# A change to a kernel

A Trainium2 kernel in raw Bass. Each change is traced through the code before it is run; then its result is given, and at the end why.

## The inputs

From the reference program:

~~~python
kernel_name = 'mk_sandwich_d1_jaxref_r4_68f5f3'
_drawn_inputs = setup_inputs
def setup_inputs(seed: int=0):
    np.random.seed(seed)
    _w = jnp.asarray
    def _L0_attn_setup():
        import jax, jax.numpy as jnp
        import numpy as np
        import math
        B, S, E, H = (4, 512, 256, 16)
        HD = E // H
        key = jax.random.key(seed)
        k1, k2, k3 = jax.random.split(key, 3)
        Q = jax.random.normal(k1, (B, S, E), dtype=jnp.float32)
        W_packed = jax.random.normal(k2, (E, 3 * E), dtype=jnp.float32) * (1.0 / math.sqrt(E))
        b_packed = jnp.zeros((3 * E,), dtype=jnp.float32)
        W_out = jax.random.normal(k3, (E, E), dtype=jnp.float32) * (1.0 / math.sqrt(E))
        b_out = jnp.zeros((E,), dtype=jnp.float32)
        return {'Q': Q, 'W_packed': W_packed, 'b_packed': b_packed, 'W_out': W_out, 'b_out': b_out}
    _L0_attn_in = _L0_attn_setup()
    def _L0_ffn_setup():
        import jax, jax.numpy as jnp
        import numpy as np
        B, M, D = (4, 512, 256)
        N, P = (64, 32)
        key = jax.random.key(seed)
        k1, k2, k3, k4 = jax.random.split(key, 4)
        x = jax.random.normal(k1, (B, M, D), dtype=jnp.float32)
        phi = jax.random.normal(k2, (D, N, P), dtype=jnp.float32) * (1.0 / np.sqrt(D))
        W = jax.random.normal(k3, (N, D, D), dtype=jnp.float32) * (1.0 / np.sqrt(D))
        b = jax.random.normal(k4, (N, D), dtype=jnp.float32) * 0.01
        return {'x': x, 'phi': phi, 'W': W, 'b': b}
    _L0_ffn_in = _L0_ffn_setup()
    _d = {'L0_attn_Q': _L0_attn_in['Q'], 'L0_attn_W_packed': _L0_attn_in['W_packed'], 'L0_attn_b_packed': _L0_attn_in['b_packed'], 'L0_attn_W_out': _L0_attn_in['W_out'], 'L0_attn_b_out': _L0_attn_in['b_out'], 'L0_ffn_phi': _L0_ffn_in['phi'], 'L0_ffn_W': _L0_ffn_in['W'], 'L0_ffn_b': _L0_ffn_in['b']}
    _x0 = _d['L0_attn_Q']
    _d['L0_attn_Q'] = jax.random.normal(jax.random.fold_in(jax.random.key(seed), 1), (8, 1024, 256), dtype=_x0.dtype)
    del _x0
    return _d
def setup_inputs(seed=0):
    import zlib
    import numpy as np
    out = dict(_drawn_inputs(seed))
    spreads = {'L0_attn_b_packed': (0.0, 0.1), 'L0_attn_b_out': (0.0, 0.1)}
    factors = {}
    for name, (base, spread) in spreads.items():
        noise = np.random.default_rng([zlib.crc32(name.encode()), seed]).standard_normal(out[name].shape)
        drawn = base * np.exp(spread * noise) if base else spread * noise
        out[name] = jnp.asarray(drawn.astype(out[name].dtype))
    for name, factor in factors.items():
        out[name] = (out[name] * factor).astype(out[name].dtype)
    return out
~~~

## The kernel

This version passes the check below. Parts that the changes do not touch are left out, as marked.

~~~python
# ... lines 1 to 4 stand in the diff
BF16 = mybir.dt.bfloat16
F32R = mybir.dt.float32r
ACT = mybir.ActivationFunctionType
ALU = mybir.AluOpType
AX = mybir.AxisListType
P = 128
HALF = 512
EPS = 1e-5
NEG = -3.0e38
HEADS, HD, QUAD = 16, 16, 4
NQUAD = HEADS // QUAD
Q_PART = (0, 0, 1, 1, 0, 2)
K_PART = (0, 1, 0, 1, 2, 0)
SCORE_ROWS = HD * len(Q_PART)
SHIFT_ROWS = 3
STAT = 6
ONE = 1
class Place:
    def __init__(self, nc, prefix):
        self.nc, self.prefix, self.stack, self.all_sems = nc, prefix, ExitStack(), []
    def __enter__(self):
        return self
    def __exit__(self, *exc):
        return self.stack.__exit__(*exc)
    def sb(self, name, shape, dt=F32):
        return self.stack.enter_context(self.nc.sbuf_tensor(f"{self.prefix}_{name}", shape, dt))
    def ps(self, name, shape, dt=F32):
        return self.stack.enter_context(self.nc.psum_tensor(f"{self.prefix}_{name}", shape, dt))
    def sem(self, name):
        s = self.stack.enter_context(self.nc.semaphore(f"{self.prefix}_{name}"))
        self.all_sems.append(s)
        return s
    def sems(self, name, n):
        return [self.sem(f"{name}{i}") for i in range(n)]
    def start_sems(self):
        with self.nc.Block() as block:
            @block.sync
            def _(sp):
                for s in self.all_sems:
                    sp.sem_inc(s, ONE)
class Steps:
    def __init__(self, eng, sem, base, per_body=None):
        self.eng, self.sem, self.base, self.n, self.per_body = eng, sem, base, 0, per_body
    def done(self, ins):
# ... lines 49 to 51 left out
    def wait(self):
        self.eng.wait_ge(self.sem, ONE + self.base + self.n)
# ... lines 54 to 57 left out
def load_constants(nc, place, ident, identb, mask):
    made = place.sem("made")
    place.start_sems()
    with nc.Block() as block:
        @block.gpsimd
        def _(pool):
            pool.memset(ident[:, :], 0.0).then_inc(made, 1)
            pool.memset(mask[:, :], 0.0).then_inc(made, 1)
# ... lines 66 to 71 left out
            pool.tensor_copy(identb[:, :], ident[:, :]).then_inc(made, 1)
            pool.wait_ge(made, ONE + 5)
class Moments:
    STEPS = 6
    def __init__(self, place, name, tiles, sign=1):
        self.sign = sign
        self.stats = place.sb(f"{name}_stats", [P, tiles, STAT])
        self.mean2, self.diff, self.dev, self.square = (place.sb(f"{name}_{n}", [P, tiles]) for n in ("mean2", "diff", "dev", "square"))
        self.mean, self.ve = place.sb(f"{name}_mean", [P, tiles]), place.sb(f"{name}_ve", [P, tiles])
    def of(self, dve, step, rows, columns):
        st = self.stats
        for i, t in enumerate(rows):
            step.done(dve.bn_stats(st[:, i, :], t))
        step.wait()
        step.done(dve.tensor_tensor(self.mean2[:, :], st[:, :, 1], st[:, :, 4], ALU.add))
        step.done(dve.tensor_tensor(self.diff[:, :], st[:, :, 1], st[:, :, 4], ALU.subtract))
        step.done(dve.tensor_tensor(self.dev[:, :], st[:, :, 2], st[:, :, 5], ALU.add))
        step.wait()
        step.done(dve.scalar_tensor_tensor(out=self.square[:, :], in0=self.diff[:, :], scalar=columns / 4, in1=self.diff[:, :],
                                           op0=ALU.mult, op1=ALU.mult))
        step.done(dve.tensor_scalar(self.mean[:, :], self.mean2[:, :], 0.5 * self.sign, None, ALU.mult))
        step.wait()
        step.done(dve.tensor_tensor(self.dev[:, :], self.dev[:, :], self.square[:, :], ALU.add))
        step.wait()
        return dve.tensor_scalar(self.ve[:, :], self.dev[:, :], 1.0 / columns, EPS, ALU.mult, ALU.add)
def rounds(eng, body, total, per, extra=0):
    for u in range(total - per):
        body(u, u % per, u // per)
    for j in range(per + extra):
        body(total - per + j, j, total // per - 1)
def at_least(u, n):
# ... lines 103 to 109 stand in the diff
    QKT = 2 * E // P
    NBUF = 4
    with Place(nc, "qkv") as place:
        sb, ps, sem, sems = place.sb, place.ps, place.sem, place.sems
        w = sb("w", [P, ET, 3 * E])
        b_qk = sb("b_qk", [P, QKT])
# ... lines 116 to 120 left out
        moments = [Moments(place, f"x{k}", NT) for k in range(2)]
        rstd = [sb(f"rstd{k}", [P, NT]) for k in range(2)]
        qk = [sb(f"qk{c}", [P, HALF]) for c in range(QKT)]
        rest = [sb(f"rest{c}", [P, HALF]) for c in range(QKT)]
        parts = [[sb(f"parts{k}{c}", [P, 3, HALF], BF16) for c in range(QKT)] for k in range(2)]
        v_ones = [sb(f"v_ones{k}", [P, NT, HEADS, 2 * HD]) for k in range(2)]
        turned = [ps(f"turned{t}", [P, HALF]) for t in range(ET)]
        qk_ps = [ps(f"qk_ps{c}", [P, HALF]) for c in range(QKT)]
# ... lines 129 to 131 left out
        x_ready = sems("x_ready", NBUF)
        ve_ready, rstd_ready, xn_ready = sem("ve_ready"), sem("rstd_ready"), sem("xn_ready")
# ... lines 134 to 136 left out
        parts_stored = sems("parts_stored", 2)
        v_ps_ready, v_ready = sem("v_ps_ready"), sem("v_ready")
        v_stored = sems("v_stored", 2)
# ... lines 140 to 142 left out
        place.start_sems()
        with nc.Block() as block:
            @block.sync
            def _(sp):
                def load(i, j):
                    i, j = i + j // NBUF, j % NBUF
                    sp.dma_start(xs[j][:, :, :], x[bass.ds(i * (NBUF // HALVES) + j // HALVES, 1),
                                                   j % HALVES * HALF:(j % HALVES + 1) * HALF, :].rearrange("o (t p) e -> p (o t) e", p=P)
                                 ).then_inc(x_ready[j], 16)
                load(0, 0)
                sp.dma_start(w[:, :, :], w_packed.rearrange("(t p) n -> p t n", p=P)).then_inc(w_ready, 16)
                sp.dma_start(b_qk[:, :], b_packed[0:2 * E].rearrange("(t p) -> p t", p=P),
# ... lines 155 to 160 stand in the diff
                    k = j % 2
                    if is_unit(u + AHEAD, UNITS):
                        if at_least(u, 1):
                            sp.wait_ge(xn_ready, ONE + u)
                        load(i, j + AHEAD)
                    columns = u * HALF if isinstance(u, int) else sp.snap(u * HALF)
                    for c in range(QKT):
                        sp.wait_ge(part2_ready, ONE + QKT * u + c + 1)
                        sp.dma_start(parts_out[:, c * P:(c + 1) * P, bass.ds(columns, HALF)].rearrange("i p n -> p i n"),
                                     parts[k][c][:, :, :]).then_inc(parts_stored[k], 16)
                    sp.wait_ge(v_ready, ONE + 2 * u + 2)
# ... lines 172 to 177 stand in the diff
                    sp.wait_ge(v_stored[k], ONE + 16 * (UNITS // 2))
            @block.gpsimd
            def _(pool):
                pool.memset(minus_half[:, :], -0.5).then_inc(const_ready, 1)
                pool.memset(v_ones[0][:, :, :, :], 1.0).then_inc(const_ready, 1)
                pool.memset(v_ones[1][:, :, :, :], 1.0).then_inc(const_ready, 1)
                pool.wait_ge(const_ready, ONE + 3)
                def root(u, k):
                    pool.wait_ge(ve_ready, ONE + u + 1)
# ... lines 187 to 192 stand in the diff
                        if c == 1 and (is_unit(u + 2, UNITS)):
                            root(u + 2, k)
                        pool.wait_ge(part1_ready, ONE + QKT * u + c + 1)
                        pool.tensor_tensor(parts[k][c][:, 2, :], rest[c][:, :], parts[k][c][:, 1, :], ALU.subtract).then_inc(part2_ready, 1)
                rounds(pool, body, UNITS, NBUF)
            @block.vector
            def _(dve):
# ... lines 200 to 206 left out
                def normalise(u, j):
                    k = j % 2
                    dve.wait_ge(rstd_ready, ONE + u + 1)
# ... lines 210 to 220 left out
                def body(u, j, i):
# ... lines 222 to 224 left out
                    for c in range(QKT):
                        dve.wait_ge(part0_ready, ONE + QKT * u + c + 1)
                        if at_least(u, 1):
                            dve.wait_ge(part2_ready, ONE + QKT * u - QKT + c + 1)
                        dve.tensor_tensor(rest[c][:, :], qk[c][:, :], parts[k][c][:, 0, :], ALU.subtract).then_inc(rest_ready, 1)
                        dve.wait_ge(rest_ready, ONE + QKT * u + c + 1)
                        dve.tensor_copy(parts[k][c][:, 1, :], rest[c][:, :]).then_inc(part1_ready, 1)
                        if more and c == 2:
                            normalise(u + 2, j + 2)
                    if at_least(u, 2):
                        dve.wait_ge(v_stored[k], ONE + 16 * stored_before(i, j))
                    for t in range(NT):
                        if t % 2 == 0:
                            dve.wait_ge(v_ps_ready, ONE + 2 * u + t // 2 + 1)
                        ins = dve.tensor_tensor(v_ones[k][:, t, :, 0:HD],
# ... lines 240 to 245 left out
            def _(act):
# ... lines 247 to 255 left out
                def body(u, j, i):
                    k = j % 2
                    for c in range(QKT):
                        act.wait_ge(qk_ps_ready, ONE + QKT * u + c + 1)
                        if at_least(u, 1):
                            act.wait_ge(rest_ready, ONE + QKT * u - QKT + c + 1)
                        act.activation(qk[c][:, :], qk_ps[c][:, :], ACT.Identity, bias=b_qk[:, c:c + 1]).then_inc(qk_ready, 1)
                        if c == 0 and at_least(u, 2):
                            act.wait_ge(parts_stored[k], ONE + 16 * QKT * stored_before(i, j))
                        act.wait_ge(qk_ready, ONE + QKT * u + c + 1)
                        act.activation(parts[k][c][:, 0, :], qk[c][:, :], ACT.Copy).then_inc(part0_ready, 1)
# ... lines 267 to 270 left out
            def _(pe):
                def turn(u, k):
# ... lines 273 to 275 left out
                    for e in range(ET):
                        for t in range(NT):
                            ins = pe.transpose(turned[e][:, t * P:(t + 1) * P], xn[k][:, t, e * P:(e + 1) * P], ident[:, :])
# ... lines 279 to 281 left out
                def body(u, j, i):
                    k = j % 2
                    pe.wait_ge(xnT_ready, ONE + u + 1)
                    for c in range(QKT):
                        if at_least(u, 1):
                            pe.wait_ge(qk_ready, ONE + QKT * u - QKT + c + 1)
# ... lines 288 to 293 left out
                    for t in range(NT):
                        if t % 2 == 0 and at_least(u, 1):
                            pe.wait_ge(v_ready, ONE + 2 * u - 2 + t // 2 + 1)
                        for e in range(ET):
                            ins = pe.matmul(v_ps[t // 2][:, t % 2, :], xnT[k][:, e, t * P:(t + 1) * P], w[:, e, 2 * E:3 * E],
                                            start=(e == 0), stop=(e == ET - 1))
# ... lines 300 to 315 stand in the diff
        gate = sb("gate", [1, 2])
        NPROB = 4
        probs = [sb(f"probs{i}", [P, QUAD, HALF]) for i in range(NPROB)]
        o_sb = sb("o_sb", [P, 2, HALF])
        den, inverse = sb("den", [P, P]), sb("inverse", [P, P])
        QT = S // P
        mx = sb("mx", [P, QUAD, QT])
        neg = sb("neg", [P, QUAD * QT])
        neg_rest = sb("neg_rest", [P, QUAD * QT])
        shift = sb("shift", [P, SHIFT_ROWS, QUAD * QT], BF16)
        shift_T = sb("shift_T", [SHIFT_ROWS * QUAD * QT, P], BF16)
        row_ps = [ps(f"row_ps{i}", [P, HALF]) for i in range(NROW)]
# ... lines 328 to 337 stand in the diff
        o_out = sem("o_out")
        o_stored = sem("o_stored")
        den_ready, inverse_made, inverse_stored = sem("den_ready"), sem("inverse_made"), sem("inverse_stored")
        shift_ready = sem("shift_ready")
# ... lines 342 to 355 stand in the diff
        NB = len(blocks)
        COLS = NB * QUAD // NCOL
        BLKS = NB // NPROB
        def wait_exp(eng, q, k):
            n = k * QUAD + QUAD - 1
            eng.wait_ge(col_used[n % NCOL], ONE + COLS * q + n // NCOL + 1)
        PV_LAG = 3
        ORDER = [((0, k), k - PV_LAG) for k in range(PV_LAG, NB)] + [((1, k), NB - PV_LAG + k) for k in range(PV_LAG)]
        def block_columns(k):
# ... lines 365 to 370 stand in the diff
                for h in range(QUAD):
                    at += block_columns(k)[2]
# ... lines 373 to 380 stand in the diff
        def gates_before(k):
            return sum(block_columns(j)[3] for j in range(k))
        GATES = gates_before(NB)
        MASKED = [masked_before(NB + i) for i in range(NPROB)]
        def use(q, u):
            return RING * q + u // NROW
        def turn_use(q):
            if isinstance(q, int) and q == B * NQUAD - 1:
                return use(q + 1, 0)
            return use(q + 1, TURN_AT)
        def quad_loop(eng, body):
# ... lines 392 to 416 stand in the diff
                                 shift_T[:, :]).then_inc(shift_loaded[g], 16)
                def store(q, g, b):
# ... lines 419 to 426 stand in the diff
                    sp.dma_start(den[:, :], out_T[b].rearrange("(h r) (c n) -> h r c n", r=2 * HD, n=P)[:, HD, :, :]).then_inc(den_ready, 16)
                def store_inverse(b):
                    sp.wait_ge(inverse_made, ONE + b + 1)
                    sp.dma_start(inverse_out[b].rearrange("h (c n) -> (h c) n", n=P), inverse[:, :]).then_inc(inverse_stored, 16)
                def body(b, g, two, three):
                    q = b * NQUAD + g
# ... lines 433 to 436 left out
                    if three:
                        load(q + 3, (g + 3) % NQUAD, b + (g + 3) // NQUAD)
                    if not (b == B - 1 and g == NQUAD - 1):
                        load_shift(q + 1, (g + 1) % NQUAD)
                    store(q, g, b)
                quad_loop(sp, body)
                load_den(B - 1)
                store_inverse(B - 1)
# ... lines 445 to 452 stand in the diff
                    q = b * NQUAD + g
                    for k in range(NB):
                        _, first, width, diagonal = block_columns(k)
                        i = k % NPROB
                        if diagonal:
                            pool.wait_ge(gate_open, ONE + 1 + GATES * q + gates_before(k))
                            wait_exp(pool, q, k)
                            pool.tensor_tensor(gate[:, 1:2], gate[:, 0:1], gate[:, 0:1], ALU.add).then_inc(gate_open, 1)
                            pool.affine_select(out=probs[i][:, :, 0:P], in_=probs[i][:, :, 0:P], compare_op=ALU.is_ge, fill=0.0,
                                               base=0, pattern=[[0, QUAD], [1, P]], channel_multiplier=-1).then_inc(probs_masked[i], 1)
                quad_loop(pool, body)
            @block.scalar
            def _(act):
                def exponentials(q, k):
                    _, first, width, diagonal = block_columns(k)
                    i = k % NPROB
                    act.wait_ge(probs_used[i], ONE + BLKS * q + k // NPROB)
                    for h in range(QUAD):
                        n = k * QUAD + h
                        slot = n % NCOL
                        act.wait_ge(col_ready[slot], ONE + COLS * q + n // NCOL + 1)
                        ins = act.activation(probs[i][:, h, 0:width], col_ps[slot][:, 0:width], ACT.Exp, scale=float(HD) ** -0.5)
                        ins.then_inc(col_used[slot], 1)
                def evacuate(q, n):
                    k = (KT, NB)[n] - 1
# ... lines 478 to 486 stand in the diff
                    q = b * NQUAD + g
                    for (ahead, k), kv in ORDER:
                        if not ahead or two or g == NQUAD - 2:
                            exponentials(q + ahead, k)
                        if kv == KT - 1:
# ... lines 492 to 495 left out
            def _(dve):
                def reduce_unit(q, u, before):
                    qt, h, k0, n = units[u]
                    slot = u % NROW
                    out = mx[:, h, qt:qt + 1]
                    dve.wait_ge(row_ready[slot], ONE + use(q, u) + 1)
                    if k0 + n < (qt + 1) * P:
                        ins = dve.tensor_reduce(out, row_ps[slot][:, 0:n], AX.X, ALU.max)
                    else:
                        if not (isinstance(q, int) and q == 0 and u < NROW):
                            dve.wait_ge(row_used[slot], ONE + use(q, u))
                        ins = dve.tensor_tensor_reduce(masked_rows[slot][:, 0:n], row_ps[slot][:, 0:n], wide_mask[:, S - n:S], 1.0,
# ... lines 508 to 515 left out
                def invert(b):
# ... lines 517 to 519 left out
                    dve.reciprocal(inverse[:, :], den[:, :]).then_inc(inverse_made, 1)
                def split_maxima(q):
                    for i in range(NROW):
                        dve.wait_ge(row_used[i], ONE + use(q, NU - NROW + i) + 1)
                    step = Steps(dve, dve_step, q * DVE_QUAD, DVE_QUAD)
                    mxf = flat(mx[:, :, :])
                    step.done(dve.tensor_scalar(shift[:, 0, :], mxf, -1.0, None, ALU.mult))
                    step.done(dve.tensor_scalar(neg[:, :], mxf, -1.0, None, ALU.mult))
                    step.wait()
                    step.done(dve.tensor_tensor(neg_rest[:, :], neg[:, :], shift[:, 0, :], ALU.subtract))
                    step.wait()
                    step.done(dve.tensor_copy(shift[:, 1, :], neg_rest[:, :]))
# ... lines 532 to 539 stand in the diff
                for u in range(NU):
                    reduce_unit(1, u, (0, 0))
                split_maxima(1)
                def body(b, g, two, three):
                    q = b * NQUAD + g
# ... lines 545 to 547 left out
                    if two:
                        for u in range(NU):
                            reduce_unit(q + 2, u, before)
                        split_maxima(q + 2)
                    elif g == NQUAD - 2:
# ... lines 553 to 557 left out
            def _(pe):
                def row_unit(q, g, u):
                    qt, h, k0, width = units[u]
                    slot = u % NROW
                    pe.wait_ge(row_used[slot], ONE + use(q, u))
                    ins = pe.matmul(row_ps[slot][:, 0:width], q_rows[g][0:SCORE_ROWS, h, qt * P:(qt + 1) * P],
                                    k_rows[g][0:SCORE_ROWS, h, k0:k0 + width], start=True, stop=True)
                    if u == TURN_AT and not (isinstance(q, int) and q == 0):
                        ins = turn(q - 1)
                    ins.then_inc(row_ready[slot], 1)
# ... lines 568 to 576 stand in the diff
                    slot = n % NCOL
                    pe.wait_ge(col_used[slot], ONE + COLS * q + n // NCOL)
                    pe.matmul(col_ps[slot][:, 0:width], k_rows[g][0:SCORE_ROWS + SHIFT_ROWS, h, kt * P:(kt + 1) * P],
                              q_rows[g][0:SCORE_ROWS + SHIFT_ROWS, h, q0:q0 + width], start=True, stop=True
                              ).then_inc(col_ready[slot], 1)
                def pv(q, g, b, k):
                    c, kt = blocks[k]
                    _, first, width, diagonal = block_columns(k)
                    i = k % NPROB
                    if k == 0:
                        pe.wait_ge(v_loaded[g], ONE + 16 * b + 16)
# ... lines 588 to 593 left out
                    last = kt == (KT - 1 if c else KT // 2 - 1)
                    for h in range(QUAD):
                        ins = pe.matmul(o_ps[h * HPAD:(h + 1) * HPAD, first:HALF], v_ones[g][:, kt, h * HPAD:(h + 1) * HPAD],
                                        probs[i][:, h, 0:width], start=(kt == 0), stop=last, skip_group_check=True)
# ... lines 598 to 607 stand in the diff
                            turn(q + 1).then_inc(row_ready[0], 1)
                        for h in range(QUAD):
                            if not ahead:
                                scores(q, g, k, h)
                            elif two or g == NQUAD - 2:
# ... lines 613 to 630 stand in the diff
                quad_loop(pe, body)
def close_attention(nc, x, att_T, w_out, b_out, ident, inverse_in, x1_out, res, phi):
    B, S, E = x.shape
    HALVES, NT, ET = S // HALF, HALF // P, E // P
    UNITS = B * HALVES
    TB = E // HD // ET
    BIAS = 3
    xfT, xf, phi_sb = res
    with Place(nc, "close") as place:
        sb, ps, sem, sems = place.sb, place.ps, place.sem, place.sems
        NBUF = 3
# ... lines 642 to 646 left out
        ones = sb("ones", [BIAS, P], BF16)
# ... lines 648 to 659 left out
        num_ready, x_ready = sems("num_ready", NBUF), sems("x_ready", NBUF)
        att_ready = sem("att_ready")
        h_ready = sem("h_ready")
        ve_ready, rstd_ready, start_ready = sems("ve_ready", 2), sems("rstd_ready", 2), sems("start_ready", 2)
        hn_ready, x1_ready, xf_ready = sem("hn_ready"), sem("x1_ready"), sem("xf_ready")
        turned_ready, xfT_ready = sem("turned_ready"), sem("xfT_ready")
        x1_stored = sems("x1_stored", NBUF)
        dve_step = sem("dve_step")
        STEPS = NT + Moments.STEPS
        place.start_sems()
        with nc.Block() as block:
            @block.sync
            def _(sp):
                def rows_of(u):
                    return slice(u // HALVES, u // HALVES + 1), slice(u % HALVES * HALF, (u % HALVES + 1) * HALF)
                def tokens(a, u):
                    b, n = rows_of(u)
                    return a[b, n, :].rearrange("o (t p) e -> p (o t) e", p=P)
                def load_num(u):
                    b, n = rows_of(u)
                    k = u % NBUF
                    rows = att_T[b, :, n].rearrange("o (t h r) n -> (o t) h r n", t=ET, r=2 * HD)
# ... lines 682 to 684 left out
                    for t in range(ET):
                        sp.dma_start(num[k][:, t, :], rows[t, :, 0:HD, :]).then_inc(num_ready[k], 16)
                        sp.dma_start(inv[k][:, t, :], inverses[t].unsqueeze(1).to_broadcast([TB, HD, HALF])).then_inc(num_ready[k], 16)
                def load_x(u):
# ... lines 689 to 691 left out
                    sp.dma_start(xs[k][:, :, :], tokens(x, u)).then_inc(x_ready[k], 16)
                def store(u):
                    sp.wait_ge(x1_ready, ONE + u + 1)
                    sp.dma_start(tokens(x1_out, u), x1[u % NBUF][:, :, :]).then_inc(x1_stored[u % NBUF], 16)
# ... lines 696 to 717 left out
            def _(pool):
                pool.memset(minus_half[:, :], -0.5).then_inc(const_ready, 1)
                pool.memset(ones[:, :], 1.0).then_inc(const_ready, 1)
# ... lines 721 to 725 left out
                def root(i, u):
# ... lines 727 to 730 left out
                    pool.tensor_tensor(rstd[i][k][:, :], moments[i][k].ve[:, :], minus_half[:, :], ALU.pow).then_inc(rstd_ready[i], 1)
                    pool.wait_ge(rstd_ready[i], ONE + u + 1)
# ... lines 733 to 743 left out
            def _(dve):
# ... lines 745 to 753 left out
                def stats(i, u, step):
                    k = u % 2
                    if i == 0:
                        dve.wait_ge(h_ready, ONE + u + 1)
                        rows = [h_ps[k][:, t, :] for t in range(NT)]
                    else:
                        dve.wait_ge(x1_ready, ONE + u + 1)
                        rows = [x1[u % NBUF][:, t, :] for t in range(NT)]
                    if u >= 2:
                        dve.wait_ge(start_ready[i], ONE + u - 1)
                    moments[i][k].of(dve, step, rows, E).then_inc(ve_ready[i], 1)
# ... lines 765 to 834 left out
def dispatch_and_experts(nc, res, x, phi, w_exp, b_exp, ident, y_out, logits_out):
    B, S, E = x.shape
    _, NEXP, SLOTS = phi.shape
    ET, MT = E // P, S // P
    CHUNKS = NEXP * SLOTS // P
    PER = P // SLOTS
    SIDES = B * SLOTS // P
    SIDE = B // SIDES
    xfT, xf, phi_sb, row_max = res
    with Place(nc, "disp") as place:
        sb, ps, sem, sems = place.sb, place.ps, place.sem, place.sems
        NPROB = 4
# ... lines 847 to 849 left out
        inverse = [sb(f"inverse{i}", [P, P]) for i in range(2)]
# ... lines 851 to 859 left out
        ring_ready, ring_used = sems("ring_ready", 2), sems("ring_used", 2)
# ... lines 861 to 867 left out
        logits_stored = sems("logits_stored", 2)
        dve_step = sem("dve_step")
        STORES, LOADS = PER * SIDES, 2
        USES = ([("L", 0), ("L", 2), ("L", 3), ("L", 4), ("L", 6)],
                [("L", 1), ("Y", 1), ("Y", 0), ("L", 5), ("L", 7)])
        def use(c, what, i):
            slot = next(r for r in range(2) if (what, i) in USES[r])
            seen, at = USES[slot], c if what == "L" else c + 1
# ... lines 876 to 885 left out
        place.start_sems()
        with nc.Block() as block:
            @block.sync
            def _(sp):
                def load_experts(c):
                    sp.dma_start(w_sb[:, :, :, :].rearrange("p x t e -> p (x t) e"),
                                 w_exp[bass.ds(c * PER, PER), :, :].rearrange("x (t p) e -> p (x t) e", p=P)).then_inc(w_ready, 16)
                    sp.dma_start(bias[:, :, :].rearrange("p x e -> p (x e)"),
                                 b_exp[bass.ds(c * PER, PER), :].rearrange("x e -> (x e)").partition_broadcast(P)).then_inc(w_ready, 16)
# ... lines 895 to 920 left out
            def _(dve):
                PER_CHUNK = 3 * MT
                buf = lambda t: probs[t % NPROB][:, :, :]
                def logits(c, t, step):
# ... lines 925 to 929 left out
                    if not (isinstance(c, int) and c == 0 and t < NPROB):
                        dve.wait_ge(slots_ready, ONE + n - NPROB + 1)
# ... lines 932 to 937 left out
                def sums(c, t, step):
# ... lines 939 to 945 left out
                    dve.reciprocal(inverse[t % 2][:, :], total[:, :]).then_inc(inverse_ready, 1)
                def add_bias(c, j):
# ... lines 948 to 951 left out
                    two = slice(j * PER // 2, (j + 1) * PER // 2)
# ... lines 953 to 966 left out
                def last():
# ... lines 968 to 971 left out
            def _(act):
# ... lines 973 to 977 left out
                def keep(c, t):
# ... lines 979 to 982 left out
                    act.activation(kept[t % 2][:, :, :], ring[slot][:, :, :], ACT.Copy).then_inc(ring_used[slot], 1)
                def body(c, before):
                    for t in range(MT):
                        act.wait_ge(shifted, ONE + MT * c + t + 1)
                        act.activation(probs[t % NPROB][:, :, :], probs[t % NPROB][:, :, :], ACT.Exp).then_inc(exp_ready, 1)
# ... lines 988 to 990 left out
                def last():
# ... lines 992 to 994 left out
            def _(pool):
                def body(c, before):
                    for t in range(MT):
                        n = MT * c + t
                        pool.wait_ge(inverse_ready, ONE + n + 1)
                        pool.tensor_tensor(probs[t % NPROB][:, :, :], probs[t % NPROB][:, :, :],
                                           inverse[t % 2][:, :].unsqueeze(1).to_broadcast([P, B, P]), ALU.mult).then_inc(probs_ready, 1)
# ... lines 1002 to 1004 left out
            def _(pe):
# ... lines 1006 to 1055 left out
                def last():
# ... lines 1057 to 1061 left out
def combine(nc, logits, row_max, y_in, x1, ident, out):
    B, CHUNKS, _, E = y_in.shape
    S = x1.shape[1]
    MT, HALVES, NT = S // P, S // HALF, HALF // P
    TILES, UNITS = B * MT, B * HALVES
    SIDES = 2
    SIDE = CHUNKS // SIDES
    GROUP = 4
    GROUPS = CHUNKS // GROUP
    NROW = 4
    with Place(nc, "comb") as place:
        sb, ps, sem, sems = place.sb, place.ps, place.sem, place.sems
        neg = sb("neg", [P, MT, B])
        rows = [sb(f"rows{i}", [P, CHUNKS, P]) for i in range(NROW)]
        total = sb("total", [P, NROW])
        inverse = sb("inverse", [P, NROW])
# ... lines 1078 to 1090 left out
        rows_ready = sems("rows_ready", NROW)
        exp_ready, inverse_ready = sem("exp_ready"), sem("inverse_ready")
        turned_ready, hi_ready, lo_ready, used = (sem(n) for n in ("turned_ready", "hi_ready", "lo_ready", "used"))
        y_ready = sems("y_ready", 2)
        y_hi_ready, y_split = sem("y_hi_ready"), sem("y_split")
        x1_ready, o_stored = sems("x1_ready", HALVES), sems("o_stored", HALVES)
        half_ready, h_ready = sem("half_ready"), sem("h_ready")
        ve_ready, rstd_ready, hn_ready, out_ready = sem("ve_ready"), sem("rstd_ready"), sem("hn_ready"), sem("out_ready")
# ... lines 1099 to 1103 left out
        place.start_sems()
        with nc.Block() as block:
            @block.sync
            def _(sp):
                def load_rows(b, t):
# ... lines 1109 to 1114 left out
                    sp.dma_start(rows[t % NROW][:, :, :].rearrange("p c n -> p (c n)"),
                                 logits[bass.ds(b, 1), t * P:(t + 1) * P, :].rearrange("o p n -> (o p) n")).then_inc(rows_ready[t % NROW], 16)
# ... lines 1117 to 1123 left out
                def tokens(a, b, s):
                    return a[bass.ds(b, 1), s * HALF:(s + 1) * HALF, :].rearrange("o (t p) e -> p (o t) e", p=P)
                def load_x1(b, s):
                    if at_least(b, 1):
                        sp.wait_ge(out_ready, ONE + HALVES * b - HALVES + s + 1)
                    sp.dma_start(x1_sb[s][:, :, :], tokens(x1, b, s)).then_inc(x1_ready[s], 16)
                def store(b, s):
                    sp.wait_ge(out_ready, ONE + HALVES * b + s + 1)
                    sp.dma_start(tokens(out, b, s), h[s][:, :, :]).then_inc(o_stored[s], 16)
# ... lines 1133 to 1158 left out
            def _(act):
# ... lines 1160 to 1170 left out
                def high(b, t, s):
                    m = SIDES * (MT * b + t) + s
                    act.wait_ge(turned_ready, ONE + m + 1)
                    if not (isinstance(b, int) and b == 0 and t == 0):
                        act.wait_ge(used, ONE + m - SIDES + 1)
                    act.activation(hi[s][:, :, :], turned[s][:, :, :], ACT.Copy).then_inc(hi_ready, 1)
                def quotient(b, t):
# ... lines 1178 to 1183 left out
                    act.wait_ge(used, ONE + SIDES * n + SIDES)
# ... lines 1185 to 1201 left out
            def _(pool):
                pool.memset(minus_half[:, :], -0.5).then_inc(const_ready, 1)
                pool.wait_ge(const_ready, ONE + 1)
                with pool.Fori(0, B) as b:
                    for s in range(HALVES):
                        u = b * HALVES + s
                        pool.wait_ge(ve_ready, ONE + u + 1)
                        pool.tensor_tensor(rstd[:, :], ve[:, :], minus_half[:, :], ALU.pow).then_inc(rstd_ready, 1)
# ... lines 1210 to 1213 left out
            def _(dve):
                def split_y(b, g, k):
# ... lines 1216 to 1219 left out
                    if at_least(b, 2):
                        dve.wait_ge(used, ONE + SIDES * MT * (b - 1))
                    part = lambda i: y_both[k][:, g * GROUP:(g + 1) * GROUP, i, :]
                    dve.tensor_copy(part(0), y_raw[g % 2][:, :, :]).then_inc(y_hi_ready, 1)
                    dve.wait_ge(y_hi_ready, ONE + r + 1)
                    dve.tensor_tensor(part(1), y_raw[g % 2][:, :, :], part(0).bitcast(F32), ALU.subtract).then_inc(y_split, 1)
                def add_low(b, t):
# ... lines 1227 to 1232 left out
                    part = h[t // NT][:, t % NT, :]
                    dve.scalar_tensor_tensor(out=part, in0=o_ps[t % 2][:, E:2 * E], scalar=inverse[:, t % NROW:t % NROW + 1], in1=part,
                                             op0=ALU.mult, op1=ALU.add).then_inc(h_ready, 1)
                def invert(b, t):
# ... lines 1237 to 1240 left out
                    dve.reciprocal(inverse[:, k:k + 1], total[:, k:k + 1]).then_inc(inverse_ready, 1)
# ... lines 1242 to 1252 left out
                def normalise(u, s):
                    dve.wait_ge(rstd_ready, ONE + u + 1)
# ... lines 1255 to 1280 left out
            def _(pe):
# ... lines 1282 to 1294 left out
                def products(b, t, s, k):
# ... lines 1296 to 1301 left out
                    for c in range(SIDE):
                        at = s * SIDE + c
# ... lines 1304 to 1307 left out
                    ins.then_inc(used, 1)
# ... lines 1309 to 1316 left out
def block_kernel(nc, x, w_packed, b_packed, w_out, b_out, phi, w_exp, b_exp, out):
    B, S, E = x.shape
    scratch = lambda name, shape, dt=F32: nc.dram_tensor(name, shape, dt).ap()
    parts = scratch("parts", (3, 2 * E, B * S), BF16)
    v_ones = scratch("v_ones", (B, P, S // P, 2 * E))
    att_T = scratch("att_T", (B, 2 * E, S))
    x1 = scratch("x1", (B, S, E))
    inverse = scratch("inverse", (B, HEADS, S))
    logits = scratch("logits", (B, S, phi.shape[1] * phi.shape[2]))
    y = scratch("y", (B, phi.shape[1] * phi.shape[2] // P, P, E))
    with Place(nc, "all") as place:
        ident = place.sb("ident", [P, P])
        identb = place.sb("identb", [P, P], BF16)
# ... lines 1330 to 1337 stand in the diff
            phi_sb = moe.sb("phi", [P, E // P, phi.shape[1] * phi.shape[2]])
            xf_sb = moe.sb("xf", [P, B * S // P, E])
            close_attention(nc, x, att_T, w_out, b_out, ident, inverse, x1, (xfT_sb, xf_sb, phi_sb), phi)
            dispatch_and_experts(nc, (xfT_sb, xf_sb, phi_sb, row_max), x, phi, w_exp, b_exp, ident, y, logits)
        combine(nc, logits, row_max, y, x1, ident, out)
_INS = ["L0_attn_Q", "L0_attn_W_packed", "L0_attn_b_packed", "L0_attn_W_out", "L0_attn_b_out", "L0_ffn_phi", "L0_ffn_W", "L0_ffn_b"]
def kernel(**inputs):
    import numpy as _np
    import concourse.bacc as _bacc
    from concourse.bass_utils import run_bass_kernel_spmd as _run
    nc = _bacc.Bacc("TRN2", target_bir_lowering=False, num_devices=1)
    arrays, args = {}, []
    for name in _INS:
        a = _np.ascontiguousarray(inputs[name])
        arrays[f"in_{name}_dram"] = a
        args.append(nc.dram_tensor(f"in_{name}_dram", a.shape, mybir.dt.from_np(a.dtype), kind="ExternalInput").ap())
    out = nc.dram_tensor("out_0_dram", inputs["L0_attn_Q"].shape, F32, kind="ExternalOutput").ap()
# ... lines 1355 to 1357 left out
~~~

## The check

Each version is built for the chip and then run in the instruction-level simulator with its race detector on. The run must end, and the outputs must be finite and agree with the reference within bounds. A version can fail by a data race, a semaphore race, a deadlock, NaN or inf, wrong values, a read of memory that it has not written, or a refusal by the build. The simulator fills memory that was never written with NaN and refuses most reads of bytes that still belong to an earlier tile. The race detector takes semaphore waits and drains, with what follows from them, as order. Queue order serves between TensorE's matmuls and transposes, except in the row-tile case below; on another engine it does not order a compute instruction's write after an earlier compute instruction's read, whatever the distance. It also counts as data races, when nothing orders them, two engines on one PSUM bank and 32-partition quadrant, reads included; two matmuls from different row tiles of one tiling mode into one bank and quadrant; and two Pool instructions in which different Q7 cores both read or both write the same 16 partitions, the cores being counted from each operand's start partition. A wait on an engine's compute instruction covers its earlier compute instructions. Most reads of SBUF or PSUM bytes last written under another tensor's name are refused, padding included.

## Change 1, to the kernel above

~~~diff
--- before.py
+++ after.py
@@ -1,4 +1,5 @@
 from contextlib import ExitStack
+from itertools import accumulate
 import concourse.bass as bass
 from concourse import mybir
 F32 = mybir.dt.float32
@@ -103,7 +104,26 @@
     return not isinstance(u, int) or u >= n
 def is_unit(u, units):
     return not isinstance(u, int) or 0 <= u < units
-def project_qkv(nc, x, w_packed, b_packed, ident, parts_out, v_out):
+class Heads:
+    TWO_ONES = 1 + 0x3F80 / 2 ** 23
+    def __init__(self, place, parts, v):
+        B, _, KT, VCOLS = v.shape
+        self.parts, self.v, self.S, self.VW = parts, v, KT * P, VCOLS // NQUAD
+        self.q_rows = [place.sb(f"q{g}", [P, QUAD, self.S], BF16) for g in range(NQUAD)]
+        self.k_rows = [place.sb(f"k{g}", [P, QUAD, self.S], BF16) for g in range(NQUAD)]
+        self.v_ones = [place.sb(f"v{g}", [P, KT, self.VW]) for g in range(NQUAD)]
+        self.loaded, self.v_loaded = place.sems("loaded", NQUAD), place.sems("v_loaded", NQUAD)
+        self.ones_ready = place.sem("ones_ready")
+    def load(self, sp, g, b):
+        tokens = slice(b * self.S, (b + 1) * self.S)
+        for rows, parts, base in ((self.q_rows[g], Q_PART, 0), (self.k_rows[g], K_PART, HEADS * HD)):
+            for i, part in enumerate(parts):
+                src = self.parts[part, base + g * QUAD * HD:base + (g + 1) * QUAD * HD, tokens]
+                sp.dma_start(rows[i * HD:(i + 1) * HD, :, :], src.rearrange("(h r) n -> r h n", r=HD)).then_inc(self.loaded[g], 16)
+        sp.dma_start(self.v_ones[g][:, :, :], self.v[b, :, :, g * self.VW:(g + 1) * self.VW]).then_inc(self.v_loaded[g], 16)
+    def ones(self, pool, g):
+        pool.memset(self.k_rows[g][SCORE_ROWS:P, :, :].rearrange("p h n -> p (h n)").bitcast(F32), self.TWO_ONES).then_inc(self.ones_ready, 1)
+def project_qkv(nc, x, w_packed, b_packed, ident, parts_out, v_out, heads):
     B, S, E = x.shape
     HALVES, NT, ET = S // HALF, HALF // P, E // P
     UNITS = B * HALVES
@@ -155,6 +175,7 @@
                              allow_slow_non_contiguous=True).then_inc(w_ready, 16)
                 sp.dma_start(b_v[:, :], b_packed[2 * E:3 * E].partition_broadcast(P)).then_inc(w_ready, 16)
                 AHEAD = NBUF - 1
+                EARLY = (4, 6, 8)
                 for j in range(1, AHEAD):
                     load(0, j)
                 def body(u, j, i):
@@ -172,6 +193,12 @@
                     sp.dma_start(v_out[bass.ds(i * (NBUF // HALVES) + j // HALVES, 1), :, j % HALVES * NT:(j % HALVES + 1) * NT, :]
                                  .rearrange("o p t n -> (o p) t n"),
                                  v_ones[k][:, :, :, :].rearrange("p t h d -> p t (h d)")).then_inc(v_stored[k], 16)
+                    if u in EARLY:
+                        if u == EARLY[0]:
+                            for i in range(2):
+                                sp.wait_ge(parts_stored[i], ONE + 16 * QKT)
+                                sp.wait_ge(v_stored[i], ONE + 16)
+                        heads.load(sp, EARLY.index(u), 0)
                 rounds(sp, body, UNITS, NBUF)
                 for k in range(2):
                     sp.wait_ge(parts_stored[k], ONE + 16 * QKT * (UNITS // 2))
@@ -187,6 +214,10 @@
                     pool.tensor_tensor(rstd[k][:, :], moments[k].ve[:, :], minus_half[:, :], ALU.pow).then_inc(rstd_ready, 1)
                 for k in range(2):
                     root(k, k)
+                pool.wait_ge(rstd_ready, ONE + 2)
+                for g in range(NQUAD):
+                    heads.ones(pool, g)
+                    pool.wait_ge(heads.ones_ready, ONE + g + 1)
                 def body(u, j, i):
                     k = j % 2
                     for c in range(QKT):
@@ -300,16 +331,13 @@
                         if t % 2:
                             ins.then_inc(v_ps_ready, 1)
                 rounds(pe, body, UNITS, NBUF)
-def attend(nc, parts_in, v_in, identb, mask, out_T, inverse_out):
-    B, _, KT, _ = v_in.shape
+def attend(nc, heads, identb, mask, out_T, inverse_out):
+    B, _, KT, _ = heads.v.shape
     S = KT * P
     HPAD = 2 * HD
-    VW = QUAD * HPAD
+    q_rows, k_rows, v_ones, loaded, v_loaded = heads.q_rows, heads.k_rows, heads.v_ones, heads.loaded, heads.v_loaded
     with Place(nc, "att") as place:
         sb, ps, sem, sems = place.sb, place.ps, place.sem, place.sems
-        q_rows = [sb(f"q{g}", [P, QUAD, S], BF16) for g in range(NQUAD)]
-        k_rows = [sb(f"k{g}", [P, QUAD, S], BF16) for g in range(NQUAD)]
-        v_ones = [sb(f"v{g}", [P, KT, VW]) for g in range(NQUAD)]
         wide_mask = sb("wide_mask", [P, S], BF16)
         NROW = 4
         masked_rows = [sb(f"masked_rows{i}", [P, HALF], BF16) for i in range(NROW)]
@@ -328,10 +356,8 @@
         NCOL = 3
         col_ps = [ps(f"col_ps{i}", [P, HALF]) for i in range(NCOL)]
         o_ps = ps("o_ps", [P, HALF])
-        loaded = sems("loaded", NQUAD)
-        v_loaded = sems("v_loaded", NQUAD)
         shift_loaded = sems("shift_loaded", NQUAD)
-        ones_ready, ones_copied, gate_open = sem("ones_ready"), sem("ones_copied"), sem("gate_open")
+        mask_ready, gate_open = sem("mask_ready"), sem("gate_open")
         row_ready, row_used = sems("row_ready", NROW), sems("row_used", NROW)
         col_ready, col_used = sems("col_ready", NCOL), sems("col_used", NCOL)
         probs_masked, probs_used = sems("probs_masked", NPROB), sems("probs_used", NPROB)
@@ -342,14 +368,14 @@
         dve_step = sem("dve_step")
         DVE_QUAD = 4
         units = []
-        for qt in reversed(range(QT)):
+        for qt in (QT - 2, QT - 1, *reversed(range(QT - 2))):
             n = (qt + 1) * P
             units += [(qt, h, 0, min(n, HALF)) for h in range(QUAD)]
             if n > HALF:
                 units += [(qt, h, HALF, n - HALF) for h in range(QUAD)]
         NU = len(units)
         RING = NU // NROW
-        TURN_AT = 12
+        TURN_AT = 4
         TURNED = (slice(0, SHIFT_ROWS * QUAD * QT), slice(HALF - P // 2, HALF))
         assert NROW == QUAD and NU % NROW == 0 and TURN_AT % NROW == 0 and units[TURN_AT][3] <= HALF - P // 2
         blocks = [(1, kt) for kt in range(KT)] + [(0, kt) for kt in range(KT // 2)]
@@ -365,6 +391,7 @@
             c, kt = blocks[k]
             first = max(0, kt * P - c * HALF)
             return c * HALF + first, first, HALF - first, kt * P >= c * HALF
+        START, CATCH_UP = 20, 56
         def paced_rows():
             marks, at = [], 0
             for (_, k), kv in ORDER:
@@ -373,8 +400,16 @@
                     marks.append(at)
                 at += QUAD * block_columns(kv)[2]
             columns = [width + 32 for _, _, _, width in units]
-            out = [sum(1 for n in range(NU) if sum(columns[:n]) + columns[n] / 2 <= sum(columns) * m / at) for m in marks]
-            out[-1] = NU
+            ends = list(accumulate(columns * B * NQUAD))
+            middle = lambda n: ends[n] - columns[n % NU] / 2
+            done, out = NU + START, []
+            for q in range(B * NQUAD):
+                until = min(done + CATCH_UP, NU * (q + 3), NU * B * NQUAD)
+                first, last = ends[done - 1], ends[until - 1]
+                out.append([done + sum(1 for n in range(done, until) if middle(n) - first <= (last - first) * m / at) for m in marks])
+                out[-1][-1] = until
+                done = until
+            assert done == NU * B * NQUAD
             return out
         def masked_before(k):
             return sum(block_columns(j)[3] for j in range(k) if j % NPROB == k % NPROB)
@@ -392,25 +427,13 @@
             for b in range(B):
                 for g in range(NQUAD):
                     body(b, g, b < B - 1 or g < NQUAD - 2, b < B - 1 or g < NQUAD - 3)
-        TWO_ONES = 1 + 0x3F80 / 2 ** 23
-        def ones_rows(g):
-            return k_rows[g][SCORE_ROWS:P, :, :].rearrange("p h n -> p (h n)").bitcast(F32)
         place.start_sems()
         with nc.Block() as block:
             @block.sync
             def _(sp):
-                def load(q, g, b, used=True):
-                    tokens = bass.ds(b * S if isinstance(b, int) else sp.snap(b * S), S)
-                    if used:
-                        sp.wait_ge(probs_used[NPROB - 1], ONE + BLKS * (q - 3))
-                    for rows, parts, base in ((q_rows[g], Q_PART, 0), (k_rows[g], K_PART, HEADS * HD)):
-                        for i, part in enumerate(parts):
-                            src = parts_in[part, base + g * QUAD * HD:base + (g + 1) * QUAD * HD, tokens]
-                            sp.dma_start(rows[i * HD:(i + 1) * HD, :, :],
-                                         src.rearrange("(h r) n -> r h n", r=HD)).then_inc(loaded[g], 16)
-                    sp.dma_start(v_ones[g][:, :, :],
-                                 v_in[bass.ds(b, 1), :, :, g * VW:(g + 1) * VW].rearrange("o p t n -> (o p) t n")
-                                 ).then_inc(v_loaded[g], 16)
+                def load(q, g, b):
+                    sp.wait_ge(probs_used[NPROB - 1], ONE + BLKS * (q - 3))
+                    heads.load(sp, g, b)
                 def load_shift(q, g):
                     sp.wait_ge(row_used[0], ONE + turn_use(q) + 1)
                     sp.dma_start(q_rows[g][SCORE_ROWS:SCORE_ROWS + SHIFT_ROWS, :, :],
@@ -419,8 +442,6 @@
                     sp.wait_ge(o_out, ONE + 2 * q + 2)
                     sp.dma_start(out_T.rearrange("b r n -> (b r) n")[bass.ds(q * P, P), :], flat(o_sb[:, :, :])
                                  ).then_inc(o_stored, 16)
-                for g in range(3):
-                    load(g, g, 0, used=False)
                 load_shift(0, 0)
                 def load_den(b):
                     sp.wait_ge(o_stored, ONE + 16 * NQUAD * (b + 1))
@@ -445,8 +466,8 @@
                 sp.wait_ge(inverse_stored, ONE + 16 * B)
             @block.gpsimd
             def _(pool):
-                pool.memset(wide_mask[:, 0:S - P], 0.0).then_inc(ones_ready, 1)
-                pool.tensor_copy(wide_mask[:, S - P:S], mask[:, :]).then_inc(ones_ready, 1)
+                pool.memset(wide_mask[:, 0:S - P], 0.0).then_inc(mask_ready, 1)
+                pool.tensor_copy(wide_mask[:, S - P:S], mask[:, :]).then_inc(mask_ready, 1)
                 pool.memset(gate[:, :], 0.0).then_inc(gate_open, 1)
                 pool.wait_ge(gate_open, ONE + 1)
                 def body(b, g, two, three):
@@ -478,9 +499,6 @@
                     act.wait_ge(probs_used[k % NPROB], ONE + BLKS * q + k // NPROB + 1)
                     act.wait_ge(o_stored, ONE + 16 * q)
                     act.activation(o_sb[:, 1 - n, :], o_ps[:, :], ACT.Copy).then_inc(o_out, 1)
-                act.wait_ge(ones_ready, ONE + 3)
-                for g in range(1, NQUAD):
-                    act.activation(ones_rows(g), ones_rows(0), ACT.Copy).then_inc(ones_copied, 1)
                 for k in range(PV_LAG):
                     exponentials(0, k)
                 def body(b, g, two, three):
@@ -532,8 +550,7 @@
                     step.wait()
                     step.end()
                     dve.tensor_tensor(shift[:, 2, :], neg_rest[:, :], shift[:, 1, :], ALU.subtract).then_inc(shift_ready, 1)
-                dve.memset(ones_rows(0), TWO_ONES).then_inc(ones_ready, 1)
-                dve.wait_ge(ones_ready, ONE + 3)
+                dve.wait_ge(mask_ready, ONE + 2)
                 for u in range(NU):
                     reduce_unit(0, u, None)
                 split_maxima(0)
@@ -568,9 +585,12 @@
                 def turn(q):
                     pe.wait_ge(shift_ready, ONE + q + 1)
                     return pe.transpose(row_ps[0][TURNED].bitcast(BF16), shift[:, :, :].rearrange("p a b -> p (a b)"), identb[:, :])
-                def rows_until(q, g, done, until):
+                def rows_until(done, until):
                     for n in range(done, until):
-                        row_unit(q, g, n)
+                        q, u = n // NU, n % NU
+                        if u == 0:
+                            pe.wait_ge(loaded[q % NQUAD], ONE + 16 * 12 * (q // NQUAD + 1))
+                        row_unit(q, q % NQUAD, u)
                 def scores(q, g, k, h):
                     q0, _, width, _ = block_columns(k)
                     kt, n = blocks[k][1], k * QUAD + h
@@ -598,10 +618,7 @@
                     ins.then_inc(probs_used[i], 1)
                 def body(b, g, two, three):
                     q = b * NQUAD + g
-                    g2, b2 = (g + 2) % NQUAD, b + (g + 2) // NQUAD
-                    if two:
-                        pe.wait_ge(loaded[g2], ONE + 16 * 12 * (b2 + 1))
-                    done = 0
+                    done = PACE[q - 1][-1] if q else NU + START
                     for n, ((ahead, k), kv) in enumerate(ORDER):
                         if not two and g == NQUAD - 2 and n == 0:
                             pe.wait_ge(row_used[0], ONE + turn_use(q + 1))
@@ -613,18 +630,12 @@
                                 if k == 0 and h == 0:
                                     pe.wait_ge(shift_loaded[(g + 1) % NQUAD], ONE + 16 * (b + (g + 1) // NQUAD + 1))
                                 scores(q + 1, (g + 1) % NQUAD, k, h)
-                            if two:
-                                rows_until(q + 2, g2, done, PACE[n * QUAD + h])
-                                done = PACE[n * QUAD + h]
+                            rows_until(done, PACE[q][n * QUAD + h])
+                            done = PACE[q][n * QUAD + h]
                         pv(q, g, b, kv)
-                    assert not two or done == NU
                 PACE = paced_rows()
-                pe.wait_ge(ones_ready, ONE + 3)
-                for g in range(2):
-                    pe.wait_ge(loaded[g], ONE + 16 * 12)
-                    rows_until(g, g, 0, NU)
+                rows_until(0, NU + START)
                 pe.wait_ge(shift_loaded[0], ONE + 16)
-                pe.wait_ge(ones_copied, ONE + NQUAD - 1)
                 for k in range(PV_LAG):
                     for h in range(QUAD):
                         scores(0, 0, k, h)
@@ -1330,8 +1341,11 @@
         with Place(nc, "mask") as m:
             mask = m.sb("mask", [P, P])
             load_constants(nc, place, ident, identb, mask)
-            project_qkv(nc, x, w_packed, b_packed, ident, parts, v_ones)
-            attend(nc, parts, v_ones, identb, mask, att_T, inverse)
+            with Place(nc, "heads") as h:
+                heads = Heads(h, parts, v_ones)
+                h.start_sems()
+                project_qkv(nc, x, w_packed, b_packed, ident, parts, v_ones, heads)
+                attend(nc, heads, identb, mask, att_T, inverse)
         row_max = place.sb("row_max", [P, S // P, B])
         with Place(nc, "moe") as moe:
             xfT_sb = moe.sb("xfT", [P, E // P, B * S])
~~~

### Trace

1. Hunks in order.
   - `accumulate` is imported.
   - `Heads` takes over q/k/v tiles, `loaded`, `v_loaded` and `ones_ready`, plus the loading and ones code.
   - SP in `project_qkv` issues `heads.load` at u = 4, 6, 8. Pool there writes the ones rows of all four `k_rows`.
   - `attend` loses those tiles and gets `mask_ready`. The `units` order becomes qt 6, 7, 5..0. `TURN_AT` goes from 12 to 4.
   - `paced_rows` paces across quads with START 20 and CATCH_UP 56.
   - Removed: the first three loads on SP, ACT's `ones_copied` copies, DVE's memset, and PE's waits on `ones_ready` and `ones_copied`. PE's `loaded` wait moves into `rows_until`.
   - `block_kernel` opens a "heads" place around both phases.

2. Space during `project_qkv`. Per partition, q is 4 x 4·1024·2 = 32 KiB, k is the same, and v is 4 x 8·128·4 = 16 KiB, so 80 KiB. The visible projection tiles are w 6, qk 8, rest 8, parts 24 and v_ones 16. The xs, xn and xnT lines are left out; their use implies about 16, 8 and 8. The sum is near 175 KiB against about 208 usable. In `attend` the same tiles exist as before. Space is not close.

3. Do the early loads read DRAM that is already written? Batch 0 is tokens 0..1023, which are units 0 and 1. `heads.load` reads `parts[..., 0:1024]` and `v[0]`. SP waits `parts_stored[i] >= ONE + 64` (QKT = 4) and `v_stored[i] >= ONE + 16` for both i. These are the units' four parts stores and one v store each, so the bytes have landed. Loads at u = 6 and 8 follow on the same queue after those waits. Stores of later units go to columns 1024 and up, which are disjoint.

4. Could unit 2's stores fill the count of 64 while unit 0's are still in flight? The Trainium skill's page on DMA warns of exactly this for two DMAs sharing one semaphore. Here ACT at u = 2, c = 0 waits `parts_stored[k]` before rewriting parts. SP's unit 2 store needs `part2_ready`, which descends from that write. `v_stored` is held likewise by DVE's `if at_least(u, 2)` wait before `v_ones[k]`. `stored_before` is left out, but its uses imply 1 there. Different increments cannot meet the wait.

5. `for i in range(2)` rebinds the body's `i`, but its last use, in the `v_out` slice, precedes the loop. `rounds` passes Python ints, so `u in EARLY` is true at 4, 6 and 8.

6. Pool ones. The memset covers partitions 96..127, 2048 fp32 words; 1 + 0x3F80/2^23 has bits 0x3F803F80, two bf16 ones. An operand starting at 96 maps its cores differently from one starting at 0, so neighbours matter. Before it stands `pool.wait_ge(rstd_ready, ONE + 2)`, covering both roots. After each memset stands `pool.wait_ge(heads.ones_ready, ONE + g + 1)`, so the body's full-height operations come after. DMAs write rows 0..95 only, so nothing overlaps.

7. Who now orders ones before `scores`? Pool waits for the last memset inside the projection Block, and PE reads only in a later Block. The kernel's phases already hand over their data at that boundary. `heads` semaphores start at ONE through `h.start_sems()` and stay allocated. The loads in flight across the boundary are covered by `loaded` and `v_loaded`.

8. Removed waits. DVE reads `wide_mask` and now waits `mask_ready, ONE + 2`, matching two Pool increments. ACT's former wait guarded only the copies. PE's initial `loaded` waits reappear at `u == 0`: quad q waits ONE + 192·(q//4 + 1), and 12 DMAs of 16 make 192.

9. Units. qt >= 4 gives 8 units each and the others 4, so NU = 48 and RING = 12. Units 0..3 are (6, h, 0, 512), 4..7 are (6, h, 512, 384), and 8..15 are qt 7. The assertion `units[4][3] <= 448` holds with 384, so the transposed bytes at columns 448..511 stay clear of the scores. Units 0..3 are unmasked (512 < 896), so skipping the `row_used` wait at q = 0 is harmless. Unit 4 is masked and waits the slot's previous use, unit 0 of the same head, which also orders `mx`. Lines 508 to 515 are left out.

10. Pace values. The prologue issues rows 0..67. Body 0 runs to min(124, 144) = 124, body 1 to 180, body 2 to 236, body 3 to min(292, 288) = 288, then 48(q+3). Body 29 reaches 1536; bodies 30 and 31 have an empty range with `ends[1535]` legal. The final assertion holds, and `PACE[q - 1][-1]` equals each start.

11. Can PE reach `scores(q + 1, ..., 0, 0)` before issuing the turn that it depends on? For body 0, `turn(1)` sits at row 100. At the mark before the first ahead score the fraction is 25600/36864 = 0.694. Rows 68..123 hold 9600 + 13696 = 23296 columns, so 16177 are allowed. Row 100's middle is 9600 + 2176 + 208 = 11984, so it has been issued. Body 1: 0.694 of 22784 is 15822 against 8656 for row 148. In body 2 only 3456 columns precede quad 4, so row 196 comes early. Later bodies place the turn sooner still. The first `turn(0)` is at row 52, inside the 68 prologue rows.

12. SP's counterpart: `load_shift(0)` waits ONE + use(1, 4) + 1 = ONE + 14 on `row_used[0]`, met after unit 4 of quad 1. The last quad takes `use(32, 0)` = 384, independent of `TURN_AT`, and PE's special turn in body 30 comes after the same 384 uses.

13. Does `turn(q - 1)` at unit 4 deadlock on `shift_ready`? PE has already issued every row of quad q-1, so DVE can finish them and split. DVE's next write of `shift` follows reduction of quad q, hence after that turn's `row_ready`. PE lags DVE's quad order only in bodies 0..2, and is back at 288 before the first inverse at b = 1.

14. Buffer reuse. Rows never pass quad q + 2, as before. `load(q + 3)` waits `probs_used[3] >= ONE + 3q`, meaning quad q-1's last pv is complete; its rows and scores precede that on PE. Quad 3's first load has no earlier user. For body 2 entering quad 4, SP's body 1 load waits only on pv of quad 0, so no cycle forms.

15. Weighing: no fault was found. The riskiest new access is the DRAM read of `parts` at u = 4, closed by the `parts_stored` and `v_stored` waits, whose counts are unambiguous through ACT's and DVE's reuse waits. Next is pacing against the ahead scores, closed by 11984 <= 16177. Some risk stays in left-out lines. The forecast is a pass.

Verdict before the run: it passes the check (chance of passing: 87 in 100).

### Result

The version passed the check. It also gave the right result on a Trainium2 chip.

## Why change 1 passed

A near version failed with a data race:

~~~text
RaceCondition: Serialization hazard (Pool instruction with Q7 core 6 writing SBUF partitions 96-111 then Pool instruction with Q7 core 0 writing SBUF partitions 96-111): the earlier instruction is Pool instruction #16 and engine Pool is only synchronized with Pool instructions through #15 when the current instruction issues; two Q7 cores both reading, or both writing, the same 16 SBUF partitions at the same time can corrupt data and hang the Pool engine (seen on trn2 hardware). Make the Pool engine wait for the earlier instruction's completion before it issues the current one.
Earlier instruction:
[cut]
~~~

From that version to this one:

~~~diff
--- before.py
+++ after.py
@@ -215,7 +215,8 @@
                 for k in range(2):
                     root(k, k)
+                pool.wait_ge(rstd_ready, ONE + 2)
                 for g in range(NQUAD):
                     heads.ones(pool, g)
-                pool.wait_ge(heads.ones_ready, ONE + NQUAD)
+                    pool.wait_ge(heads.ones_ready, ONE + g + 1)
                 def body(u, j, i):
                     k = j % 2
~~~

The place most easily broken is on Pool in `project_qkv`, where the new memsets stand directly behind the roots. `root(1, 1)` runs `tensor_tensor` on `rstd[k][:, :]`, starting at partition 0, so core 6 writes partitions 96-111. `heads.ones` writes `k_rows[g][SCORE_ROWS:P, ...]`, starting at partition 96, so core 0 writes those same partitions. The tensors differ, yet two cores write one group of 16 partitions. The message states the rule: such instructions need a completion wait between them. The Trainium skill's GPSIMD page supplies the ground: consecutive Pool instructions are not a barrier between Q7 cores.

The near version lacked `pool.wait_ge(rstd_ready, ONE + 2)`. Its message has core 6 writing 96-111 and then core 0 writing them, with Pool synchronised only through #15. The pair is likely the second root (#16) and the first memset. The added wait completes both roots first.

The other edit replaces one wait for `ONE + NQUAD` by a wait after each memset. All four memsets start at partition 96, so each core keeps its own partitions. The cited pair does not show these waits to be needed, and a version with only the first wait was not run. Either form finishes the memsets before the body's operations that start at partition 0.

The trace in hindsight. The forecast was right. Step 6 decided it: it noted that an operand starting at 96 maps its cores differently and closed the risk with `pool.wait_ge(rstd_ready, ONE + 2)`, the line whose absence fits the near version's message. Step 15 ranked the DRAM read and the pacing as riskier.

The recount agrees for rows 68..123 (23296 columns), row 100's middle (11984) and the limit of 16177.

Step 4 inferred `stored_before`, step 2 the hidden tile sizes, and step 13 the place of the first inverse, from left-out lines. The pass settles the doubts about early loads and pacing for the checked run.

To carry over. When a Pool instruction on a partition slice is placed beside Pool instructions that start at partition 0, count the Q7 cores from each operand's start. Where different cores both read, or both write, the same 16 partitions, require a completion wait or an explicit drain between them even where the tensors differ.
